# Gated state-space mixing layer followed by a soft mixture-of-experts layer

A Trainium2 kernel in raw Bass, and a series of changes to it. Each change is traced through the code, then its result is given.

After a setup phase, the kernel runs `PASSES` passes, each over two halves `j` of `BP` sequences. Each engine merges its visits for the two halves with `run`, sorted by `p + SKEW * j`, and half `j` uses `bank[4 * j]` to `bank[4 * j + 3]` and its own copy of each `two` buffer. An expert loop then takes two experts per trip into `eo`, and an output loop combines `eo` with `combT` and adds `x1tok`. Order between engines comes from hand-counted semaphores: `wait` asks for a count within pass `it`, and `wait_before` asks for everything from the passes before it. Nine pairs of semaphores carry `base=1` and are raised to 1 by `start_from_base`, while `eo_ps` and `eo_done` are raised to 1 by plain `sem_inc` calls.

## The inputs

The reference program's inputs, by name, type and shape:

~~~text
L0_attn_x: float32 [8, 256, 128]
L0_attn_norm_w: float32 [128]
L0_attn_in_proj_w: float32 [772, 128]
L0_attn_conv_w: float32 [256, 4]
L0_attn_conv_b: float32 [256]
L0_attn_A_log: float32 [4]
L0_attn_D: float32 [4]
L0_attn_dt_bias: float32 [4]
L0_attn_out_proj_w: float32 [128, 256]
L0_ffn_norm_gamma: float32 [128]
L0_ffn_slot_norm_gamma: float32 [128]
L0_ffn_slot_embeds: float32 [8, 64, 128]
L0_ffn_w1: float32 [8, 128, 512]
L0_ffn_b1: float32 [8, 512]
L0_ffn_w2: float32 [8, 512, 128]
L0_ffn_b2: float32 [8, 128]
L0_c: float32 [8, 128]
L0_wmod: float32 [128, 768]
~~~

## The kernel

This version passes the check below. Parts that the changes do not touch are left out, as marked.

~~~python
import concourse.bass as bass
from concourse import mybir
from contextlib import ExitStack
def kernel_body(
    nc: bass.Bass,
    x: bass.AP,
    norm_w: bass.AP,
    in_proj_w: bass.AP,
    conv_w: bass.AP,
    conv_b: bass.AP,
    A_log: bass.AP,
    D: bass.AP,
    dt_bias: bass.AP,
    out_proj_w: bass.AP,
    norm_gamma: bass.AP,
    slot_norm_gamma: bass.AP,
    slot_embeds: bass.AP,
    w1: bass.AP,
    b1: bass.AP,
    w2: bass.AP,
    b2: bass.AP,
    c: bass.AP,
    wmod: bass.AP,
    out: bass.AP,
):
    fp32, bf16, fp16 = mybir.dt.float32, mybir.dt.bfloat16, mybir.dt.float16
    ALU = mybir.AluOpType
    ACT = mybir.ActivationFunctionType
    AX = mybir.AxisListType
    B, L, DM = x.shape
    H = A_log.shape[0]
    DI = out_proj_w.shape[1]
    HD = DI // H
    TAPS = conv_w.shape[1]
    E, S, _ = slot_embeds.shape
    HID = w1.shape[2]
    P = 128
    CT = DI // P
    NT = L // P
    SL = E * S
    MT = SL // P
    HC = HID // P
    BP = 2
    TP = BP * NT
    W = BP * L
    LN_EPS, RMS_EPS, NORM_FLOOR = 1e-5, 1e-6, 1e-12
    ROWS = in_proj_w.shape[0]
    ROW_BLOCKS = ROWS // P
    Z0, X0, B0, C0 = 0, DI, 2 * DI, 2 * DI + P
    DT0 = 2 * DI + 2 * P
    SHIFT = 64.0
    ATANH_TERMS = [1.0 / k for k in range(15, 1, -2)]
    PART_ROW = 32
    ctx = ExitStack()
    with ctx:
        def sb(name, shape, dt=fp32):
            return ctx.enter_context(nc.sbuf_tensor(name, shape, dt))
        per_pass = {}
        base_value = {}
        def sem(name, count=1, base=0):
            per_pass[name] = count
            base_value[name] = base
            return name, [ctx.enter_context(nc.semaphore(f"{name}_{j}")) for j in range(2)]
        def wait(eng, s, j, it, k=None):
            name, sems = s
            n = per_pass[name]
            eng.wait_ge(sems[j], it * n + ((n if k is None else k) + base_value[name]))
        def hold(eng):
            eng.sem_inc(s_held, 1)
        def wait_before(eng, s, j, it):
            name, sems = s
            eng.wait_ge(sems[j], it * per_pass[name] + base_value[name])
        def start_from_base(eng, *names):
            for name, sems in names:
                for j in range(2):
                    eng.sem_inc(sems[j], base_value[name])
        s_held = ctx.enter_context(nc.semaphore("s_held"))
        ident = sb("ident", [P, P])
        ident_b = sb("ident_b", [P, P], bf16)
        ident_shift = sb("ident_shift", [P, P], fp16)
        neg_shift = sb("neg_shift", [P, P], fp16)
        ones_sq = sb("ones_sq", [P, P])
        neg_half = sb("neg_half", [P, TP])
        causal = sb("causal", [P, P])
        future = sb("future", [P, P], bf16)
        eo = sb("eo", [P, B, MT, P + 1])
        as_loaded = eo[:, :, :, :].rearrange("p b m d -> p (b m d)")
        w_nat = as_loaded[:, 0:ROW_BLOCKS * P].rearrange("p (n d) -> p n d", n=ROW_BLOCKS)
# ... lines 89 to 106 left out
        RC = RB2 + E
        RCB = RC + B
        RNW = RCB + CT
        RG, RSG = RNW + 1, RNW + 2
        VR = RSG + 1
# ... lines 112 to 119 left out
        sgn_r = sb("sgn_r", [B, P])
        slotsT = sb("slotsT", [P, E, B, S])
        x1tok = sb("x1tok", [P, B * NT, P])
        combT = sb("combT", [P, B, MT, L])
        def two(name, shape, dt=fp32):
            return [sb(f"{name}{j}", shape, dt) for j in range(2)]
        xin = two("xin", [P, TP, P])
        bst = two("bst", [P, TP, 6])
        mv = two("mv", [P, TP, 2])
        root = two("root", [P, TP])
        ms = two("ms", [P, TP])
        hh = two("hh", [P, TP, P])
        basis = two("basis", [P, TP, P])
        mods_bc = two("mods_bc", [P, BP, 5, P])
        xnT = two("xnT", [P, W])
        zsT = two("zsT", [P, CT, W])
        xcT = two("xcT", [P, CT, W])
        xhT = two("xhT", [P, CT, W])
        BT = two("BT", [P, W])
        CTr = two("CTr", [P, W])
        dv = two("dv", [P, 8, TP * H])
        Q = two("Q", [P, TP, P], bf16)
        ksm = two("ksm", [P, W], bf16)
        rsm = two("rsm", [P, H, W], bf16)
        gm = two("gm", [P, BP, 3, P])
# ... lines 145 to 156 left out
        bank = [ctx.enter_context(nc.psum_tensor(f"bank{i}", [P, 512], fp32)) for i in range(8)]
        s_in = ctx.enter_context(nc.semaphore("s_in"))
        s_in2 = ctx.enter_context(nc.semaphore("s_in2"))
        s_pool = ctx.enter_context(nc.semaphore("s_pool"))
        s_pe0 = ctx.enter_context(nc.semaphore("s_pe0"))
        s_dve0 = ctx.enter_context(nc.semaphore("s_dve0"))
        s_act0 = ctx.enter_context(nc.semaphore("s_act0"))
        s_ready = ctx.enter_context(nc.semaphore("s_ready"))
        s_mod = ctx.enter_context(nc.semaphore("s_mod"))
        s_eo_ones = ctx.enter_context(nc.semaphore("s_eo_ones"))
# ... lines 167 to 192 left out
        cum_ps = sem("cum_ps")
        parts_done = sem("parts_done")
        parts_ps = sem("parts_ps")
        ksm_done = sem("ksm_done")
        rsm_in = sem("rsm_in", 48)
        g_ps = sem("g_ps", 2)
        g_done = sem("g_done", 2)
        xht_ps = sem("xht_ps", 2)
        dtx_done = sem("dtx_done", 2)
        seg_ps = sem("seg_ps", 6)
        seg_done = sem("seg_done", 6)
        m_done = sem("m_done", 6)
        y_ps = sem("y_ps", 2, base=1)
        yg_done = sem("yg_done")
        o_ps = sem("o_ps")
        x1_done = sem("x1_done")
        lt_ps = sem("lt_ps", 4)
        lt_done = sem("lt_done", 4)
        diag_r_done = sem("diag_r_done", 2)
        ls_ps = sem("ls_ps", 4)
        diag_c_done = sem("diag_c_done", 2)
        disp_ps = sem("disp_ps", 4)
        comb_ps = sem("comb_ps", 4)
        disp_done = sem("disp_done", 4)
        comb_done = sem("comb_done", 4)
        slots_ps = sem("slots_ps", 4)
        slots_done = sem("slots_done", 2, base=1)
        slotsT_ps = sem("slotsT_ps", 2)
        slotsT_done = sem("slotsT_done", 2, base=1)
        DVE_STEPS = 36
        dve_own = sem("dve_own", DVE_STEPS)
        w1_sb = two("w1_sb", [P, HID])
        w2_sb = two("w2_sb", [P, HC, P])
        act_h = [zsT[0], zsT[1]], [xcT[0], xcT[1]]
        eoT = seg_e[0][:, 0:2, :].rearrange("p a (b e s) -> p (a b) e s", e=2, s=S)
        w1_in = sem("w1_in", 16)
        w2_in = sem("w2_in", 16)
        hid_ps = sem("hid_ps", HC)
        gelu_done = sem("gelu_done", HC, base=1)
        eoT_ps = sem("eoT_ps", base=1)
        eoT_done = sem("eoT_done", base=1)
        eo_ps = ctx.enter_context(nc.semaphore("eo_ps"))
        eo_done = ctx.enter_context(nc.semaphore("eo_done"))
        cb_done = sem("cb_done")
        comb_out_ps = sem("comb_out_ps", NT, base=1)
        y_out = sem("y_out", base=1)
        y_sent = sem("y_sent", 16, base=1)
        rden_done = sem("rden_done")
        rden = two("rden", [P, NT])
        cbuf = xhT
        yout = xin
        mod_dram = nc.dram_tensor("mod_dram", (B, 6 * P), fp32, kind="Internal").ap()
        PASSES = B // (2 * BP)
        SKEW = 6
        VV, NABS, EDT, U, U2, PP, DTH, WD = range(8)
        N_IN, N_IN2 = 16 * 11, 16 * (4 + H)
        POOL_ALL = 17 + 2
        SETUP_VEC = 1
        SETUP_SE = SETUP_VEC + MT
        SETUP_CS = SETUP_SE + 2
        def run(visits, it):
            for pos, j, f in sorted(((p + SKEW * j, j, n) for j in range(2) for n, (p, _) in enumerate(visits)),
                                    key=lambda v: (v[0], v[1], v[2])):
                visits[f][1](j, it)
        def tile_cols(t, n=P):
            return slice(t * n, t * n + n)
        block = ctx.enter_context(nc.Block())
        @block.sync
        def _(sp):
            x_v = x.rearrange("b (n p) d -> p (b n) d", p=P)
            start_from_base(sp, y_sent)
            out_v = out.rearrange("b (n p) d -> p (b n) d", p=P)
            def load_x(j, it):
                sp.dma_start(xin[j][:, :, :], x_v[:, bass.ds(it * 2 * TP + j * TP, TP), :]).then_inc(x_in[1][j], 16)
            for j in range(2):
                load_x(j, 0)
            vecs = [
                (RB1, E * HC, b1.rearrange("e (c p) -> (e c) p", p=P)),
                (RB2, E, b2),
                (RC, B, c),
                (RCB, CT, conv_b.rearrange("(c p) -> c p", p=P)),
                (RNW, 1, norm_w.rearrange("(o p) -> o p", o=1)),
                (RG, 1, norm_gamma.rearrange("(o p) -> o p", o=1)),
# ... lines 276 to 285 left out
            def send_parts(j, it):
                wait(sp, ksm_done, j, it)
                hold(sp)
                wait_before(sp, y_ps, j, it)
                hold(sp)
                for r in range(3):
                    sp.dma_start(
                        rsm[j][r:r + 1, :, :],
                        ksm[j][PART_ROW + H * r:PART_ROW + H * (r + 1), :],
                    ).then_inc(rsm_in[1][j], 16)
            def load_mods(j, it):
                for bi in range(BP):
                    sp.dma_start(mods_bc[j][:, bi, :, :].rearrange("p m d -> p (m d)"),
                                 mod_dram[bass.ds(it * 2 * BP + (j * BP + bi), 1), 0:5 * P].broadcast_to((P, 5 * P))
                                 ).then_inc(mods_in[1][j], 16)
# ... lines 301 to 305 left out
            def next_x(j, it):
                wait(sp, basis_done, j, it)
                hold(sp)
                load_x(j, it + 1)
            def next_mods(j, it):
                wait(sp, h_done, j, it, 2)
                hold(sp)
                load_mods(j, it + 1)
            SP_VISITS = [(12.56, send_parts)]
# ... lines 315 to 317 left out
            def load_w(j, it):
                sp.dma_start(w1_sb[j][:, :], w1[bass.ds(it * 2 + j, 1), :, :].rearrange("o d h -> d (o h)")
                             ).then_inc(w1_in[1][j], 16)
                sp.dma_start(w2_sb[j][:, :, :],
                             w2[bass.ds(it * 2 + j, 1), :, :].rearrange("o (c p) d -> p (o c) d", p=P)
                             ).then_inc(w2_in[1][j], 16)
            for j in range(2):
                load_w(j, 0)
            with sp.Fori(0, E // 2 - 1) as it:
                for j in range(2):
                    wait(sp, hid_ps, j, it)
                    hold(sp)
                    wait(sp, eoT_ps, j, it)
                    hold(sp)
                    load_w(j, it + 1)
            with sp.Fori(0, B // 2) as it:
                for j in range(2):
                    wait(sp, y_out, j, it)
                    hold(sp)
                    sp.dma_start(out_v[:, bass.ds((it * 2 + j) * NT, NT), :],
                                 yout[j][:, 0:NT, :]).then_inc(y_sent[1][j], 16)
            for j in range(2):
                wait(sp, y_sent, j, B // 2 - 1)
                hold(sp)
        @block.gpsimd
        def _(pool):
# ... lines 344 to 379 left out
            pool.wait_ge(s_act0, MT)
            nc.gpsimd.tensor_scalar(se_r[:, :], se_ss[:, :], NORM_FLOOR ** 2 / DM, None, ALU.max).then_inc(s_pool, 1)
            pool.wait_ge(s_pool, POOL_ALL + 1)
            nc.gpsimd.tensor_tensor(se_r[:, :], se_r[:, :], neg_half[:, 0:MT], ALU.pow).then_inc(s_pool, 1)
            pool.wait_ge(s_ready, 2)
            nc.gpsimd.memset(eo[:, :, :, P:P + 1], 1.0).then_inc(s_eo_ones, 1)
            def inverse_root(kind, n, src):
                def visit(j, it):
# ... lines 388 to 392 left out
                    nc.gpsimd.tensor_scalar(root[j][:, :], src(j), (LN_EPS, RMS_EPS, NORM_FLOOR ** 2 / DM)[kind], None,
                                            ALU.max if kind == 2 else ALU.add).then_inc(pool_own[1][j], 1)
                    wait(pool, pool_own, j, it, n + 1 + (n >= 2))
                    nc.gpsimd.tensor_tensor(root[j][:, :], root[j][:, :], neg_half[:, :], ALU.pow
                                            ).then_inc(root_done[1][j], 1)
                return visit
            def add_basis(j, it):
                wait(pool, h_done, j, it, 1)
                for bi in range(BP):
                    t = slice(bi * NT, (bi + 1) * NT)
                    q = nc.gpsimd.tensor_tensor(basis[j][:, t, :], hh[j][:, t, :],
                                                mods_bc[j][:, bi, 2, :].unsqueeze(1).broadcast_to((P, NT, P)), ALU.mult)
                q.then_inc(pool_own[1][j], 1)
                wait(pool, pool_own, j, it, 3)
                nc.gpsimd.tensor_tensor(basis[j][:, :, :], basis[j][:, :, :], xin[j][:, :, :], ALU.add
                                        ).then_inc(basis_done[1][j], 1)
            variances = lambda j: mv[j][:, :, 1]
            mean_squares = lambda j: ms[j][:, :]
            with pool.Fori(0, PASSES) as it:
                run([(0.5, inverse_root(0, 0, variances)), (2.5, inverse_root(1, 1, mean_squares)),
                     (3.5, add_basis), (28.5, inverse_root(0, 2, variances)),
                     (32.5, inverse_root(2, 3, mean_squares))], it)
        @block.tensor
        def _(pe):
            def mm(o, lhsT, rhs, start=True, stop=True):
                return nc.tensor.matmul(o, lhsT, rhs, start=start, stop=stop)
            start_from_base(pe, y_ps, eoT_ps, comb_out_ps)
            pe.sem_inc(eo_ps, 1)
            pe.wait_ge(s_pool, POOL_ALL)
            pe.wait_ge(s_in, N_IN)
            nc.tensor.transpose(bank[0][:, 0:VR], vec_nat[:, :], ident[0:VR, 0:VR]).then_inc(s_pe0, 1)
            for n in range(ROW_BLOCKS):
                q = nc.tensor.transpose(bank[1 + n // 4][:, tile_cols(n % 4)], w_nat[:, n, :], ident[:, :])
            q = nc.tensor.transpose(bank[3][:, 0:H], dt_nat[:, :], ident[0:H, 0:H])
            for k in range(CT):
                q = nc.tensor.transpose(bank[3][:, tile_cols(1 + k)], wo_nat[:, tile_cols(k)], ident[:, :])
            q.then_inc(s_pe0, 1)
            pe.wait_ge(s_dve0, SETUP_SE)
            for m in range(MT):
                q = nc.tensor.transpose(bank[4][:, tile_cols(m)], se_nat[:, m, :], ident[:, :])
# ... lines 433 to 439 left out
            def t_xn(layer):
                def visit(j, it):
                    wait(pe, xn_done, j, it, layer + 1)
                    if layer == 0:
                        wait_before(pe, slots_done, j, it)
                        wait_before(pe, slotsT_done, j, it)
                    for t in range(TP):
                        q = nc.tensor.transpose(bank[4 * j][:, tile_cols(t)], xn2tok[j][:, t, 0:P], ident[:, :])
                    q.then_inc(xnT_ps[1][j], 1)
                return visit
            def project1(j, it):
                b0, b1, b2, b3 = bank[4 * j:4 * j + 4]
                wait(pe, xnT_done, j, it, 1)
                for t in range(TP):
                    q = mm(b3[:, t * H:(t + 1) * H], xnT[j][:, tile_cols(t)], winT[:, DT0:ROWS])
                q.then_inc(dt_ps[1][j], 1)
                mm(b0[:, :], winT[:, X0:X0 + P], xnT[j][:, :]).then_inc(x_ps[1][j], 1)
                mm(b1[:, :], winT[:, X0 + P:X0 + 2 * P], xnT[j][:, :]).then_inc(x_ps[1][j], 1)
                mm(b2[:, :], winT[:, B0:B0 + P], xnT[j][:, :]).then_inc(bc_ps[1][j], 1)
            def project2(j, it):
                wait(pe, v_done, j, it)
                mm(bank[4 * j + 3][:, :], winT[:, C0:C0 + P], xnT[j][:, :]).then_inc(bc_ps[1][j], 1)
                wait(pe, bc_done, j, it, 1)
                mm(bank[4 * j + 2][:, :], winT[:, Z0:Z0 + P], xnT[j][:, :]).then_inc(z_ps[1][j], 1)
            def project3(j, it):
                wait(pe, bc_done, j, it, 2)
                mm(bank[4 * j + 3][:, :], winT[:, Z0 + P:Z0 + 2 * P], xnT[j][:, :]).then_inc(z_ps[1][j], 1)
            def scores(j, it):
                for bi in range(BP):
                    wait(pe, conv_done, j, it, bi + 1)
                    o = bank[4 * j + bi]
                    t0 = bi * L
                    mm(o[:, 0:L], BT[j][:, t0:t0 + P], CTr[j][:, t0:t0 + L])
                    mm(o[:, L:L + P], BT[j][:, t0 + P:t0 + L], CTr[j][:, t0 + P:t0 + L]).then_inc(g_ps[1][j], 1)
            def running_sums(j, it):
                wait(pe, w_done, j, it)
                wait(pe, zs_done, j, it, 1)
                o = bank[4 * j + 2]
                mm(o[:, 0:TP * H], causal[:, :], dv[j][:, WD, :], stop=False)
                w4 = dv[j][:, WD, :].rearrange("p (b n h) -> p b n h", b=BP, n=NT)
                o4 = o[:, 0:TP * H].rearrange("p (b n h) -> p b n h", b=BP, n=NT)
                mm(o4[:, :, 1, :], ones_sq[:, :], w4[:, :, 0, :], start=False).then_inc(cum_ps[1][j], 1)
            def part_rows(j, it):
                wait(pe, parts_done, j, it)
                o = bank[4 * j + 2][:, :].bitcast(bf16)
                for t in range(TP):
                    q = nc.tensor.transpose(o[:, tile_cols(t)], Q[j][:, t, :], ident_b[:, :])
                q.then_inc(parts_ps[1][j], 1)
# ... lines 488 to 519 left out
            def y_of(bi):
                def visit(j, it):
                    wait(pe, dtx_done, j, it, 2)
                    wait(pe, m_done, j, it, 3 * bi + 3)
                    for h in range(H):
                        o = bank[4 * j + h // 2][(h % 2) * HD:(h % 2 + 1) * HD, bi * L:(bi + 1) * L]
                        mm(o, dtx[j][:, bi * NT, h * HD:(h + 1) * HD],
                           seg_m[j][:, h // 2, (h % 2) * L:(h % 2 + 1) * L], stop=False)
                        q = mm(o[:, P:L], dtx[j][:, bi * NT + 1, h * HD:(h + 1) * HD],
                               seg_m[j][:, 2, tile_cols(h)], start=False)
                    q.then_inc(y_ps[1][j], 1)
                return visit
            def project_out(j, it):
                wait(pe, yg_done, j, it)
                wait(pe, seg_done, j, it, 6)
                for t in range(TP):
                    for k in range(CT):
                        q = mm(bank[4 * j + 2][:, tile_cols(t)], xhT[j][:, k, tile_cols(t)], woT[:, k, :],
                               start=k == 0, stop=k == CT - 1)
                q.then_inc(o_ps[1][j], 1)
            def logits(bi):
                def visit(j, it):
                    wait(pe, xnT_done, j, it, 2)
                    if bi:
                        wait(pe, slots_done, j, it, bi)
                    for n in range(NT):
                        mm(bank[4 * j + n][:, :], xnT[j][:, tile_cols(bi * NT + n)],
                           snT[:, :]).then_inc(lt_ps[1][j], 1)
                return visit
            def t_logits(bi):
                def visit(j, it):
                    if bi:
                        wait(pe, slotsT_done, j, it, bi)
                    wait(pe, lt_done, j, it, 2 * bi + 2)
                    for m in range(MT):
# ... lines 555 to 577 left out
            def fill_slots(bi):
                def visit(j, it):
                    wait(pe, disp_done, j, it, 2 * bi + 2)
                    for m in range(MT):
                        o = bank[4 * j + m // 2][:, (m % 2) * (P + 1):(m % 2 + 1) * (P + 1)]
                        for n in range(NT):
                            q = mm(o, e_disp[j][:, n, tile_cols(m)], xn2tok[j][:, bi * NT + n, :],
                                   start=n == 0, stop=n == NT - 1)
                        if m % 2:
                            q.then_inc(slots_ps[1][j], 1)
                return visit
            def t_slots(bi):
                def visit(j, it):
                    wait(pe, slots_done, j, it, bi + 1)
                    wait(pe, comb_done, j, it, 2 * bi + 2)
                    for m in range(MT):
                        q = nc.tensor.transpose(bank[4 * j + 2][:, tile_cols(m)], slots[j][:, m, :], ident[:, :])
                    q.then_inc(slotsT_ps[1][j], 1)
                return visit
# ... lines 597 to 607 left out
            for j in range(2):
                wait(pe, slotsT_done, j, PASSES - 1)
            with pe.Fori(0, E // 2) as it:
                for j in range(2):
                    wait(pe, w1_in, j, it)
                    for k in range(HC):
                        if j == 0:
                            wait_before(pe, gelu_done, 1, it)
                        else:
                            wait(pe, gelu_done, 0, it, k + 1)
                        mm(bank[k][:, :], w1_sb[j][:, tile_cols(k)],
                           slotsT[:, bass.ds(it * 2 + j, 1), :, :].rearrange("p e b s -> p (e b s)")
                           ).then_inc(hid_ps[1][j], 1)
                for j in range(2):
                    wait(pe, w2_in, j, it)
                    wait(pe, gelu_done, j, it)
                    wait_before(pe, eoT_done, j, it)
                    for k in range(HC):
                        q = mm(bank[4 + j][:, :], w2_sb[j][:, k, :], act_h[j][k // 2][:, k % 2, :],
                               start=k == 0, stop=k == HC - 1)
                    q.then_inc(eoT_ps[1][j], 1)
                for j in range(2):
                    wait(pe, eoT_done, j, it)
                pe.wait_ge(eo_done, it * 2 + 1)
                for b in range(B):
                    q = nc.tensor.transpose(bank[6 + b // 4][:, tile_cols(b % 4)],
                                            eoT[:, b, :, :].rearrange("p e s -> p (e s)"), ident[:, :])
                    if b % 4 == 3:
                        q.then_inc(eo_ps, 1)
            pe.wait_ge(eo_done, E + 1)
            pe.wait_ge(s_eo_ones, 1)
            with pe.Fori(0, B // 2) as it:
                for j in range(2):
                    wait(pe, cb_done, j, it)
                    wait_before(pe, y_out, j, it)
                    for n in range(NT):
                        for m in range(MT):
                            q = mm(bank[2 * j + n][:, 0:P + 1], cbuf[j][:, m // 2, (m % 2) * L + n * P:(m % 2) * L + n * P + P],
                                   eo[:, bass.ds(it * 2 + j, 1), m, :].rearrange("p b d -> p (b d)"),
                                   start=m == 0, stop=m == MT - 1)
                        q.then_inc(comb_out_ps[1][j], 1)
        @block.scalar
        def _(act):
            A = nc.scalar.activation
            start_from_base(act, slotsT_done, gelu_done)
            act.sem_inc(eo_done, 1)
            nc.scalar.preload_act_table(ACT.Exp)
            act.wait_ge(s_in, N_IN)
            for m in range(MT):
                A(se_sq[:, :], se_nat[:, m, :], ACT.Square, scale=float(DM) ** -0.5, accum_out=se_ss[:, m:m + 1]).then_inc(s_act0, 1)
                act.wait_ge(s_act0, m + 1)
            act.wait_ge(s_in2, N_IN2)
            A(expA_t[:, :], expA_row[:, :], ACT.Exp).then_inc(s_act0, 1)
            act.wait_ge(s_dve0, SETUP_VEC)
            A(cs_t[:, :], vecT[:, RC:RC + B], ACT.Tanh, scale=0.5).then_inc(s_act0, 1)
            act.wait_ge(s_ready, 1)
            def mods(j, it, bi):
                return bass.ds(it * 2 * BP + j * BP + bi, 1)
            def mean_squares(layer):
                def visit(j, it):
                    wait(act, h_done, j, it, layer + 1)
                    for t in range(TP):
                        q = A(xn2tok[j][:, t, 0:P], hh[j][:, t, :], ACT.Square, scale=float(DM) ** -0.5,
                              accum_out=ms[j][:, t:t + 1])
                    q.then_inc(ms_done[1][j], 1)
                return visit
            def copy_xnT(layer):
                def visit(j, it):
                    wait(act, xnT_ps, j, it, layer + 1)
                    A(xnT[j][:, :], bank[4 * j][:, :], ACT.Copy).then_inc(xnT_done[1][j], 1)
                return visit
            def first_tap(j, it):
                for k in range(CT):
                    wait(act, x_ps, j, it, k + 1)
                    A(xcT[j][:, k, :], bank[4 * j + k][:, :], ACT.Identity, bias=vecT[:, RCB + k:RCB + k + 1],
                      scale=convw[:, k, TAPS - 1:TAPS]).then_inc(tap0_done[1][j], 1)
                wait(act, bc_ps, j, it, 1)
                A(BT[j][:, :], bank[4 * j + 2][:, :], ACT.Copy).then_inc(bc_done[1][j], 1)
            def exp_dt(j, it):
                wait(act, nabs_done, j, it)
                A(dv[j][:, EDT, :], dv[j][:, NABS, :], ACT.Exp).then_inc(edt_done[1][j], 1)
            def copy_c(j, it):
                wait(act, bc_ps, j, it, 2)
                A(CTr[j][:, :], bank[4 * j + 3][:, :], ACT.Copy).then_inc(bc_done[1][j], 1)
            def tanh_xz(k):
                def visit(j, it):
                    wait(act, z_ps, j, it, k + 1)
                    A(zsT[j][:, k, :], bank[4 * j + 2 + k][:, :], ACT.Tanh, scale=0.5).then_inc(zt_done[1][j], 1)
                    wait(act, conv_done, j, it, k + 1)
                    A(xhT[j][:, k, :], xcT[j][:, k, :], ACT.Tanh, scale=0.5).then_inc(xt_done[1][j], 1)
                return visit
            def copy_scores(j, it):
                for bi in range(BP):
                    wait(act, g_ps, j, it, bi + 1)
                    A(gm[j][:, bi, :, :].rearrange("p n t -> p (n t)"), bank[4 * j + bi][:, 0:3 * P], ACT.Copy
                      ).then_inc(g_done[1][j], 1)
            def copy_parts(j, it):
                wait(act, parts_ps, j, it)
                A(ksm[j][:, :], bank[4 * j + 2][:, :].bitcast(bf16)[:, 0:W], ACT.Copy).then_inc(ksm_done[1][j], 1)
            def decay(f):
                def visit(j, it):
                    wait(act, seg_ps, j, it, f + 1)
                    if f >= 3:
                        wait(act, m_done, j, it, f - 2)
                    A(seg_e[j][:, f % 3, :], bank[4 * j + 2 + f % 2][:, :], ACT.Exp).then_inc(seg_done[1][j], 1)
                return visit
            def copy_logits(bi):
                def visit(j, it):
                    for n in range(NT):
                        wait(act, lt_ps, j, it, 2 * bi + n + 1)
                        A(lt_sb[j][:, n, :], bank[4 * j + n][:, :], ACT.Copy).then_inc(lt_done[1][j], 1)
                return visit
            def exps(bi):
                def visit(j, it):
                    for n in range(NT):
                        wait(act, disp_ps, j, it, 2 * bi + n + 1)
                        A(e_disp[j][:, n, :], bank[4 * j + n][:, :], ACT.Exp).then_inc(disp_done[1][j], 1)
                    for m2 in range(2):
                        wait(act, comb_ps, j, it, 2 * bi + m2 + 1)
                        A(combT[:, mods(j, it, bi), 2 * m2:2 * m2 + 2, :].rearrange("p b m t -> p (b m t)"),
                          bank[4 * j + 2 + m2][:, :], ACT.Exp).then_inc(comb_done[1][j], 1)
                return visit
            def copy_slotsT(bi):
                def visit(j, it):
                    wait(act, slotsT_ps, j, it, bi + 1)
                    A(slotsT[:, :, mods(j, it, bi), :].rearrange("p e b s -> p e (b s)"),
                      bank[4 * j + 2][:, :].rearrange("p (e s) -> p e s", e=E),
                      ACT.Identity, scale=vecT[:, RG:RG + 1]).then_inc(slotsT_done[1][j], 1)
                return visit
            visits = [(2, mean_squares(0)), (4, copy_xnT(0)), (6, first_tap), (7, exp_dt), (8, copy_c),
# ... lines 738 to 740 left out
            for bi in range(BP):
                o = 9 * bi
                visits += [(36.1 + o, copy_logits(bi)), (40 + o, exps(bi)), (43.5 + o, copy_slotsT(bi))]
            with act.Fori(0, PASSES) as it:
                run(visits, it)
            with act.Fori(0, E // 2) as it:
                for j in range(2):
                    for k in range(HC):
                        wait(act, hid_ps, j, it, k + 1)
                        wait_before(act, eoT_ps, j, it)
                        A(act_h[j][k // 2][:, k % 2, :], bank[k][:, :], ACT.Gelu,
                          bias=vecT[:, bass.ds(it * 2 * HC + (RB1 + j * HC + k), 1)]).then_inc(gelu_done[1][j], 1)
                for g in range(2):
                    act.wait_ge(eo_ps, it * 2 + (g + 2))
                    A(eo[:, 4 * g:4 * g + 4, bass.ds(it, 1), 0:P].rearrange("p b m d -> p b (m d)"),
                      bank[6 + g][:, :].rearrange("p (b d) -> p b d", b=4), ACT.Copy).then_inc(eo_done, 1)
        @block.vector
        def _(dve):
            V = nc.vector
            start_from_base(dve, slots_done, eoT_done, y_out)
            n0 = [0]
            def step0(q):
                n0[0] += 1
                q.then_inc(s_dve0, 1)
                dve.wait_ge(s_dve0, n0[0])
            dve.wait_ge(s_pe0, 1)
            step0(V.tensor_copy(vecT[:, :], bank[0][:, 0:VR]))
            assert n0[0] == SETUP_VEC
            dve.wait_ge(s_pool, POOL_ALL + 2)
            for m in range(MT):
                step0(V.tensor_scalar(se_nat[:, m, :], se_nat[:, m, :], se_r[:, m:m + 1], None, ALU.mult))
            assert n0[0] == SETUP_SE
            dve.wait_ge(s_act0, MT + 2)
            step0(V.scalar_tensor_tensor(cs[:, :], cs_t[:, :], 1.0, vecT[:, RC:RC + B], ALU.add, ALU.mult))
            step0(V.tensor_scalar(cs[:, :], cs[:, :], 0.5, None, ALU.mult))
            assert n0[0] == SETUP_CS
            dve.wait_ge(s_pe0, 2)
# ... lines 778 to 793 left out
            for g, sg in ((mod_rows[:, 2, :], sgn_r[:, :]), (gbT[:, :], sgn_T[:, :])):
# ... lines 795 to 798 left out
                step0(V.tensor_tensor(g, g, sg, ALU.mult))
            dve.sem_inc(s_ready, 2)
            count = [0, 0]
            def step(j, it, q):
                count[j] += 1
                q.then_inc(dve_own[1][j], 1)
                wait(dve, dve_own, j, it, count[j])
            def x1_tile(j, it, t, n=1):
                return x1tok[:, bass.ds(it * 2 * TP + (j * TP + t), n), :]
            def layer_input(layer, j, it, t):
                if layer == 0:
                    return xin[j][:, t, :]
                return x1_tile(j, it, t).rearrange("p t d -> p (t d)")
            def statistics(layer):
                def visit(j, it):
                    if layer == 0:
                        count[j] = 0
                        wait(dve, x_in, j, it)
                    hold(dve)
                    for t in range(TP):
                        q = V.bn_stats(bst[j][:, t, :], layer_input(layer, j, it, t))
                    step(j, it, q)
                    hold(dve)
                    for t in range(TP):
                        q = V.bn_aggr(mv[j][:, t, :], bst[j][:, t, :])
                    q.then_inc(var_done[1][j], 1)
                return visit
            def modulate(layer):
                def visit(j, it):
                    wait(dve, root_done, j, it, 2 * layer + 1)
                    for t in range(TP):
# ... lines 830 to 841 left out
            def unit(layer):
                def visit(j, it):
                    wait(dve, root_done, j, it, 2 * layer + 2)
                    for t in range(TP):
                        q = V.tensor_scalar(xn2tok[j][:, t, 0:P], hh[j][:, t, :], root[j][:, t:t + 1], None, ALU.mult)
                    q.then_inc(xn_done[1][j], 1)
                return visit
# ... lines 849 to 888 left out
            def silus(k):
                def visit(j, it):
                    wait(dve, zt_done, j, it, k + 1)
                    V.scalar_tensor_tensor(zsT[j][:, k, :], zsT[j][:, k, :], 1.0, bank[4 * j + 2 + k][:, :],
                                           ALU.add, ALU.mult).then_inc(zs_done[1][j], 1)
                    wait(dve, xt_done, j, it, k + 1)
                    V.scalar_tensor_tensor(xhT[j][:, k, :], xhT[j][:, k, :], 1.0, xcT[j][:, k, :],
                                           ALU.add, ALU.mult).then_inc(xh_done[1][j], 1)
                return visit
# ... lines 898 to 901 left out
                def part(i):
                    return Q[j][:, :, PART_ROW + i * H:PART_ROW + (i + 1) * H]
# ... lines 904 to 908 left out
            def dt_times_x(j, it):
                for bi in range(BP):
                    wait(dve, xht_ps, j, it, bi + 1)
                    V.tensor_tensor(
                        dtx[j][:, bi * NT:(bi + 1) * NT, :].rearrange("p t (h d) -> p (t h) d", h=H),
                        bank[4 * j + bi][:, :].rearrange("p (g d) -> p g d", d=HD),
                        dv[j][:, DTH, bi * NT * H:(bi + 1) * NT * H].unsqueeze(2).broadcast_to((P, NT * H, HD)),
                        ALU.mult).then_inc(dtx_done[1][j], 1)
            def weigh(f):
                def visit(j, it):
                    bi, g = divmod(f, 3)
                    wait(dve, seg_done, j, it, f + 1)
                    if f >= 3:
                        wait(dve, y_ps, j, it, 1)
                    if g < 2:
                        n, s = 2, gm[j][:, bi, 0:2, :].rearrange("p n t -> p (n t)")
# ... lines 925 to 931 left out
            def gate(j, it):
                wait(dve, y_ps, j, it)
                for k in range(CT):
                    q = V.scalar_tensor_tensor(xhT[j][:, k, :], xhT[j][:, k, :], d_half[:, k:k + 1],
                                               bank[4 * j + k][:, :], ALU.mult, ALU.add)
                step(j, it, q)
                V.tensor_tensor(xhT[j][:, :, :], xhT[j][:, :, :], zsT[j][:, :, :], ALU.mult
                                ).then_inc(yg_done[1][j], 1)
# ... lines 940 to 950 left out
            def token_max(bi):
                def visit(j, it):
                    wait(dve, lt_done, j, it, 2 * bi + 2)
                    step(j, it, V.reduce_max(rmax[j][:, :], lt_sb[j][:, :, :], AX.X))
                    V.tensor_tensor(diag_r[j][:, :, :], ident_shift[:, :].unsqueeze(1).broadcast_to((P, NT, P)),
                                    rmax[j][:, :].unsqueeze(2).broadcast_to((P, NT, P)), ALU.mult
                                    ).then_inc(diag_r_done[1][j], 1)
                return visit
            def slot_max(bi):
                def visit(j, it):
                    for m2 in range(2):
                        wait(dve, ls_ps, j, it, 2 * bi + m2 + 1)
                        q = V.reduce_max(cmax[j][:, 2 * m2:2 * m2 + 2],
                                         bank[4 * j + 2 + m2][:, :].rearrange("p (m t) -> p m t", m=2), AX.X)
                    step(j, it, q)
                    V.tensor_tensor(diag_c[j][:, :, :], ident_shift[:, :].unsqueeze(1).broadcast_to((P, MT, P)),
                                    cmax[j][:, :].unsqueeze(2).broadcast_to((P, MT, P)), ALU.mult
                                    ).then_inc(diag_c_done[1][j], 1)
                return visit
            def norm_slots(bi):
                def visit(j, it):
# ... lines 972 to 976 left out
                    for m2 in range(2):
                        q = V.tensor_tensor(slots[j][:, 2 * m2:2 * m2 + 2, :], ps[m2][:, :, 0:P],
                                            rcs[j][:, 2 * m2:2 * m2 + 2].unsqueeze(2).broadcast_to((P, 2, P)), ALU.mult)
                    q.then_inc(slots_done[1][j], 1)
                return visit
            visits = [(0, statistics(0)), (1, modulate(0)), (3, unit(0)), (6, dt_in), (7, conv(0)),
                      (8, softplus), (9, conv(1)), (10, silus(0)), (10.8, silus(1)),
                      (12, parts), (13, dt_times_x),
                      (16, weigh(0)), (16.1, weigh(1)), (18, weigh(2)), (20, weigh(3)), (21, weigh(4)), (22.5, weigh(5)),
                      (25, gate), (27, x1), (28, statistics(1)),
                      (31, modulate(1)), (33, unit(1))]
            for bi in range(BP):
                o = 9 * bi
                visits += [(37 + o, token_max(bi)), (38 + o, slot_max(bi)), (42 + o, norm_slots(bi))]
            with dve.Fori(0, PASSES) as it:
                run(visits, it)
            assert count == [DVE_STEPS] * 2, count
            with dve.Fori(0, E // 2) as it:
                for j in range(2):
                    wait(dve, eoT_ps, j, it)
                    dve.wait_ge(eo_ps, it * 2 + 1)
                    V.scalar_tensor_tensor(eoT[:, :, j, :], bank[4 + j][:, :].rearrange("p (b s) -> p b s", b=B),
                                           vecT[:, bass.ds(it * 2 + (RB2 + j), 1)],
                                           gbT[:, :].unsqueeze(2).broadcast_to((P, B, S)), ALU.add, ALU.mult
                                           ).then_inc(eoT_done[1][j], 1)
            with dve.Fori(0, B // 2) as it:
                for j in range(2):
                    wait_before(dve, comb_out_ps, j, it)
                    V.tensor_copy(cbuf[j][:, :, :].rearrange("p a b -> p (a b)"),
                                  combT[:, bass.ds(it * 2 + j, 1), :, :].rearrange("p b m t -> p (b m t)")
                                  ).then_inc(cb_done[1][j], 1)
                for j in range(2):
                    wait_before(dve, y_sent, j, it)
                    for n in range(NT):
                        wait(dve, comb_out_ps, j, it, n + 1)
                        ps = bank[2 * j + n]
                        q = V.reciprocal(rden[j][:, n:n + 1], ps[:, P:P + 1])
                    q.then_inc(rden_done[1][j], 1)
                    wait(dve, rden_done, j, it)
                    for n in range(NT):
                        q = V.scalar_tensor_tensor(yout[j][:, n, :], bank[2 * j + n][:, 0:P], rden[j][:, n:n + 1],
                                                   x1tok[:, bass.ds(it * 2 * NT + (j * NT + n), 1), :]
                                                   .rearrange("p t d -> p (t d)"), ALU.mult, ALU.add)
                    q.then_inc(y_out[1][j], 1)
_INS = ["L0_attn_x", "L0_attn_norm_w", "L0_attn_in_proj_w", "L0_attn_conv_w", "L0_attn_conv_b", "L0_attn_A_log",
        "L0_attn_D", "L0_attn_dt_bias", "L0_attn_out_proj_w", "L0_ffn_norm_gamma", "L0_ffn_slot_norm_gamma",
        "L0_ffn_slot_embeds", "L0_ffn_w1", "L0_ffn_b1", "L0_ffn_w2", "L0_ffn_b2", "L0_c", "L0_wmod"]
def kernel(**inputs):
# ... lines 1025 to 1030 left out
    for name in _INS:
        a = _np.ascontiguousarray(inputs[name])
        arrays[f"in_{name}_dram"] = a
        args.append(nc.dram_tensor(f"in_{name}_dram", a.shape, _mybir.dt.from_np(a.dtype), kind="ExternalInput").ap())
    shape = inputs["L0_attn_x"].shape
    args.append(nc.dram_tensor("out_0_dram", shape, _mybir.dt.float32, kind="ExternalOutput").ap())
# ... lines 1037 to 1040 left out
~~~

## The check

Each version is built for the chip and then run in the instruction-level simulator with its race detector on. The run must end, and the outputs must be finite and agree with the reference within bounds. A version can fail by a data race (a PSUM bank conflict among them), a semaphore race, a deadlock, NaN or inf, wrong values, a read of memory that it has not written, or a refusal by the build. The simulator fills memory that was never written with NaN and refuses most reads of bytes that still belong to an earlier tile.

## Change 1, to the kernel above

~~~diff
--- before.py
+++ after.py
@@ -64,16 +64,12 @@
         def wait(eng, s, j, it, k=None):
             name, sems = s
             n = per_pass[name]
-            eng.wait_ge(sems[j], it * n + ((n if k is None else k) + base_value[name]))
+            eng.wait_ge(sems[j], it * n + (n if k is None else k))
         def hold(eng):
             eng.sem_inc(s_held, 1)
         def wait_before(eng, s, j, it):
             name, sems = s
-            eng.wait_ge(sems[j], it * per_pass[name] + base_value[name])
-        def start_from_base(eng, *names):
-            for name, sems in names:
-                for j in range(2):
-                    eng.sem_inc(sems[j], base_value[name])
+            eng.wait_ge(sems[j], it * per_pass[name])
         s_held = ctx.enter_context(nc.semaphore("s_held"))
         ident = sb("ident", [P, P])
         ident_b = sb("ident_b", [P, P], bf16)
@@ -202,7 +198,7 @@
         seg_ps = sem("seg_ps", 6)
         seg_done = sem("seg_done", 6)
         m_done = sem("m_done", 6)
-        y_ps = sem("y_ps", 2, base=1)
+        y_ps = sem("y_ps", 2)
         yg_done = sem("yg_done")
         o_ps = sem("o_ps")
         x1_done = sem("x1_done")
@@ -216,9 +212,9 @@
         disp_done = sem("disp_done", 4)
         comb_done = sem("comb_done", 4)
         slots_ps = sem("slots_ps", 4)
-        slots_done = sem("slots_done", 2, base=1)
+        slots_done = sem("slots_done", 2)
         slotsT_ps = sem("slotsT_ps", 2)
-        slotsT_done = sem("slotsT_done", 2, base=1)
+        slotsT_done = sem("slotsT_done", 2)
         DVE_STEPS = 36
         dve_own = sem("dve_own", DVE_STEPS)
         w1_sb = two("w1_sb", [P, HID])
@@ -228,22 +224,22 @@
         w1_in = sem("w1_in", 16)
         w2_in = sem("w2_in", 16)
         hid_ps = sem("hid_ps", HC)
-        gelu_done = sem("gelu_done", HC, base=1)
-        eoT_ps = sem("eoT_ps", base=1)
-        eoT_done = sem("eoT_done", base=1)
+        gelu_done = sem("gelu_done", HC)
+        eoT_ps = sem("eoT_ps")
+        eoT_done = sem("eoT_done")
         eo_ps = ctx.enter_context(nc.semaphore("eo_ps"))
         eo_done = ctx.enter_context(nc.semaphore("eo_done"))
         cb_done = sem("cb_done")
-        comb_out_ps = sem("comb_out_ps", NT, base=1)
-        y_out = sem("y_out", base=1)
-        y_sent = sem("y_sent", 16, base=1)
+        comb_out_ps = sem("comb_out_ps", NT)
+        y_out = sem("y_out")
+        y_sent = sem("y_sent", 16)
         rden_done = sem("rden_done")
         rden = two("rden", [P, NT])
         cbuf = xhT
         yout = xin
         mod_dram = nc.dram_tensor("mod_dram", (B, 6 * P), fp32, kind="Internal").ap()
         PASSES = B // (2 * BP)
-        SKEW = 6
+        SKEW = 14
         VV, NABS, EDT, U, U2, PP, DTH, WD = range(8)
         N_IN, N_IN2 = 16 * 11, 16 * (4 + H)
         POOL_ALL = 17 + 2
@@ -260,7 +256,6 @@
         @block.sync
         def _(sp):
             x_v = x.rearrange("b (n p) d -> p (b n) d", p=P)
-            start_from_base(sp, y_sent)
             out_v = out.rearrange("b (n p) d -> p (b n) d", p=P)
             def load_x(j, it):
                 sp.dma_start(xin[j][:, :, :], x_v[:, bass.ds(it * 2 * TP + j * TP, TP), :]).then_inc(x_in[1][j], 16)
@@ -416,8 +411,6 @@
         def _(pe):
             def mm(o, lhsT, rhs, start=True, stop=True):
                 return nc.tensor.matmul(o, lhsT, rhs, start=start, stop=stop)
-            start_from_base(pe, y_ps, eoT_ps, comb_out_ps)
-            pe.sem_inc(eo_ps, 1)
             pe.wait_ge(s_pool, POOL_ALL)
             pe.wait_ge(s_in, N_IN)
             nc.tensor.transpose(bank[0][:, 0:VR], vec_nat[:, :], ident[0:VR, 0:VR]).then_inc(s_pe0, 1)
@@ -628,13 +621,13 @@
                     q.then_inc(eoT_ps[1][j], 1)
                 for j in range(2):
                     wait(pe, eoT_done, j, it)
-                pe.wait_ge(eo_done, it * 2 + 1)
+                pe.wait_ge(eo_done, it * 2)
                 for b in range(B):
                     q = nc.tensor.transpose(bank[6 + b // 4][:, tile_cols(b % 4)],
                                             eoT[:, b, :, :].rearrange("p e s -> p (e s)"), ident[:, :])
                     if b % 4 == 3:
                         q.then_inc(eo_ps, 1)
-            pe.wait_ge(eo_done, E + 1)
+            pe.wait_ge(eo_done, E)
             pe.wait_ge(s_eo_ones, 1)
             with pe.Fori(0, B // 2) as it:
                 for j in range(2):
@@ -649,8 +642,6 @@
         @block.scalar
         def _(act):
             A = nc.scalar.activation
-            start_from_base(act, slotsT_done, gelu_done)
-            act.sem_inc(eo_done, 1)
             nc.scalar.preload_act_table(ACT.Exp)
             act.wait_ge(s_in, N_IN)
             for m in range(MT):
@@ -751,13 +742,12 @@
                         A(act_h[j][k // 2][:, k % 2, :], bank[k][:, :], ACT.Gelu,
                           bias=vecT[:, bass.ds(it * 2 * HC + (RB1 + j * HC + k), 1)]).then_inc(gelu_done[1][j], 1)
                 for g in range(2):
-                    act.wait_ge(eo_ps, it * 2 + (g + 2))
+                    act.wait_ge(eo_ps, it * 2 + g + 1)
                     A(eo[:, 4 * g:4 * g + 4, bass.ds(it, 1), 0:P].rearrange("p b m d -> p b (m d)"),
                       bank[6 + g][:, :].rearrange("p (b d) -> p b d", b=4), ACT.Copy).then_inc(eo_done, 1)
         @block.vector
         def _(dve):
             V = nc.vector
-            start_from_base(dve, slots_done, eoT_done, y_out)
             n0 = [0]
             def step0(q):
                 n0[0] += 1
@@ -814,7 +804,6 @@
                     if layer == 0:
                         count[j] = 0
                         wait(dve, x_in, j, it)
-                    hold(dve)
                     for t in range(TP):
                         q = V.bn_stats(bst[j][:, t, :], layer_input(layer, j, it, t))
                     step(j, it, q)
@@ -994,7 +983,7 @@
             with dve.Fori(0, E // 2) as it:
                 for j in range(2):
                     wait(dve, eoT_ps, j, it)
-                    dve.wait_ge(eo_ps, it * 2 + 1)
+                    dve.wait_ge(eo_ps, it * 2)
                     V.scalar_tensor_tensor(eoT[:, :, j, :], bank[4 + j][:, :].rearrange("p (b s) -> p b s", b=B),
                                            vecT[:, bass.ds(it * 2 + (RB2 + j), 1)],
                                            gbT[:, :].unsqueeze(2).broadcast_to((P, B, S)), ALU.add, ALU.mult
~~~

The change starts every semaphore at zero by dropping the bases from `sem` calls, waits and `start_from_base`, sets `SKEW` to 14, and removes the first `hold(dve)` in `statistics`. Two things are to be checked: whether every threshold, those on `eo_ps` and `eo_done` included, still counts exactly the increments it needs, and whether `bn_stats` still starts only after its input and `bst[j]` are ready.

The nine names that lose `base=1`, from `y_ps` to `y_sent`, are the nine in the deleted `start_from_base` calls, and `wait` and `wait_before` ask one less for each. Every such wait needs the same real increments: `wait_before(dve, y_sent, j, it)` asks `it * 16`, all earlier stores. `eo_ps` gains 2 per iteration, after the transposes into `bank[6]` and `bank[7]`, so `it * 2 + g + 1` is the one for `bank[6 + g]`, and the vector engine's `it * 2` covers earlier reads of `eoT`. `eo_done` gains 2 copies per iteration; `it * 2` frees both banks and `E` is `2 * (E // 2)`.

`hold(dve)` increments `s_held`. The Trainium skill's page on PSUM says a sequencer increment waits only for dispatch, so it fenced no data. For layer 0, `wait(dve, x_in, j, it)` still stands before `bn_stats`. For layer 1, `statistics` prints no wait on `x1`, whose lines are left out; since the kernel above passes and `hold` fenced no data, the order of the `x1tok` write before `bn_stats` rests on something else, which the diff does not touch. Before `bst[j]` is rewritten, a `modulate` waits for `root_done`, computed from the `mv[j]` that `bn_aggr` made of it.

`SKEW = 14` shifts every `j = 1` position alike on all engines, and the printed visits wait on the semaphores of their own `j`, so a wait that pointed to an earlier position still does.

Verdict: it passes the check.

Result: the version passed the check.

## Change 2, to the kernel above

~~~diff
--- before.py
+++ after.py
@@ -243,7 +243,7 @@
         yout = xin
         mod_dram = nc.dram_tensor("mod_dram", (B, 6 * P), fp32, kind="Internal").ap()
         PASSES = B // (2 * BP)
-        SKEW = 6
+        SKEW = 14
         VV, NABS, EDT, U, U2, PP, DTH, WD = range(8)
         N_IN, N_IN2 = 16 * 11, 16 * (4 + H)
         POOL_ALL = 17 + 2
@@ -260,7 +260,6 @@
         @block.sync
         def _(sp):
             x_v = x.rearrange("b (n p) d -> p (b n) d", p=P)
-            start_from_base(sp, y_sent)
             out_v = out.rearrange("b (n p) d -> p (b n) d", p=P)
             def load_x(j, it):
                 sp.dma_start(xin[j][:, :, :], x_v[:, bass.ds(it * 2 * TP + j * TP, TP), :]).then_inc(x_in[1][j], 16)
~~~

The change sets `SKEW` to 14 instead of 6 and removes the call `start_from_base(sp, y_sent)` from the sync block. Two things are to be checked: whether the visit orders that `run` builds with the new `SKEW` leave no cycle of waits between engines, and whether `y_sent` can reach the value that `wait_before(dve, y_sent, j, it)` asks for in the first iteration.

`run` sorts visits by `p + SKEW * j`, with one position scale for all engines. Within a half the waits run up that scale: `inverse_root(0, 0, variances)` at 0.5, `modulate(0)` at 1, `mean_squares(0)` at 2, Pool again at 2.5, `unit(0)` at 3. These visits wait on the semaphores of their own `j`, so 14 is added to both ends of each wait of half 1 and it still points to an earlier visit. The lag closes no circle.

`y_sent` keeps `base=1`, but nothing adds that 1 once `start_from_base(sp, y_sent)` is gone, so it starts at 0. In the output loop at `it = 0`, `wait_before(dve, y_sent, j, it)` asks for `0 * 16 + 1 = 1`. The store that adds 16 stands on SP behind `wait(sp, y_out, j, it)`, which asks for `0 + 1 + 1 = 2`. `y_out` has 1 from the vector engine's `start_from_base`; its second comes from the last write of `yout[0]`, behind the vector engine's own wait. Each engine waits for the other, and no output is stored.

Verdict: it deadlocks.

Result: the version deadlocked.

~~~text
DeadlockException: Deadlock detected!
simulate(): machine quiescent with 5 timeline(s) still parked — deadlock:
  Core 0: DVE waits for SP, SP waits for DVE.
  The program has branches, so an instruction said to be still to come may never run.
  Core 0: DVE is stuck at I-2007 (RegisterAlu, just before kernel.py:1012): y_sent_0 (Sem242) is 0 and must be >= 1. SP I-181 (DMACopy, kernel.py:336) would add 16, but comes 2 instructions after I-172, where SP is stuck.
  Core 0: SP is stuck at I-172 (EventSemaphore, just before kernel.py:336): y_out_0 (Sem240) is 1 and must be >= 2. DVE I-2026 (TensorScalarPtr, kernel.py:1016) would add 1, but comes 8 instructions after I-2007, where DVE is stuck.
[cut]
~~~

## Change 3, to the kernel above

~~~diff
--- before.py
+++ after.py
@@ -751,13 +751,12 @@
                         A(act_h[j][k // 2][:, k % 2, :], bank[k][:, :], ACT.Gelu,
                           bias=vecT[:, bass.ds(it * 2 * HC + (RB1 + j * HC + k), 1)]).then_inc(gelu_done[1][j], 1)
                 for g in range(2):
-                    act.wait_ge(eo_ps, it * 2 + (g + 2))
+                    act.wait_ge(eo_ps, it * 2 + g + 1)
                     A(eo[:, 4 * g:4 * g + 4, bass.ds(it, 1), 0:P].rearrange("p b m d -> p b (m d)"),
                       bank[6 + g][:, :].rearrange("p (b d) -> p b d", b=4), ACT.Copy).then_inc(eo_done, 1)
         @block.vector
         def _(dve):
             V = nc.vector
-            start_from_base(dve, slots_done, eoT_done, y_out)
             n0 = [0]
             def step0(q):
                 n0[0] += 1
~~~

The change lowers the scalar engine's threshold on `eo_ps` from `it * 2 + (g + 2)` to `it * 2 + g + 1` and removes the vector engine's `start_from_base` call for `slots_done`, `eoT_done` and `y_out`. Two things are to be checked: whether the `eo_ps` wait still covers the transposes into `bank[6 + g]`, and whether the first-iteration waits on those three semaphores can be met.

`pe.sem_inc(eo_ps, 1)` stays, so `eo_ps` begins at 1 and the transposes add 2 per iteration. At `it = 0`, `g = 0` the scalar engine asks for 1, which is met with no transpose done. At `g = 1` it asks for 2, which the transposes into `bank[6]` meet while it reads `bank[7]`. The wait no longer covers its bank. That is a race, but it lies in the expert loop, behind the pass loop.

The three semaphores keep `base=1` and start at 0. In the first pass `t_xn(0)` issues `wait_before(pe, slots_done, j, it)`, which asks for `0 * 2 + 1 = 1`. The vector engine adds to `slots_done` in `norm_slots`, at position 42. Ahead of it, `token_max(0)` at 37 waits for `lt_done`, which `copy_logits` gives after `lt_ps`, which `logits` gives after two counts of `xnT_done`. `copy_xnT` gives those after `xnT_ps`, which is the increment at the end of `t_xn`. `project1` waits for `xnT_done` as well, so `dt_ps` and `x_ps` stay at 0, and the vector engine stops before 37 already, at the first visit that needs what they announce. PE waits for the vector engine and the vector engine for PE.

Verdict: it deadlocks.

Result: the version deadlocked.

~~~text
DeadlockException: Deadlock detected!
simulate(): machine quiescent with 9 timeline(s) still parked — deadlock:
  Core 0: DVE waits for PE, PE waits for DVE.
  The program has branches, so an instruction said to be still to come may never run.
  Core 0: DVE is stuck at I-1441 (TensorTensor, kernel.py:851): dt_ps_0 (Sem132) is 0 and must be >= 1. PE I-369 (Matmult, kernel.py:418) would add 1, but comes 8 instructions after I-360, where PE is stuck.
  Core 0: PE is stuck at I-360 (EventSemaphore, just before kernel.py:447): slots_done_0 (Sem214) is 0 and must be >= 1. DVE I-1881 (TensorTensor, kernel.py:977) would add 1, but comes 226 instructions after I-1441, where DVE is stuck; 1 more instruction would add to it.
[cut]
~~~

## Change 4, on top of change 1

~~~diff
--- before.py
+++ after.py
@@ -56,10 +56,8 @@
         def sb(name, shape, dt=fp32):
             return ctx.enter_context(nc.sbuf_tensor(name, shape, dt))
         per_pass = {}
-        base_value = {}
-        def sem(name, count=1, base=0):
+        def sem(name, count=1):
             per_pass[name] = count
-            base_value[name] = base
             return name, [ctx.enter_context(nc.semaphore(f"{name}_{j}")) for j in range(2)]
         def wait(eng, s, j, it, k=None):
             name, sems = s
@@ -125,6 +123,7 @@
         root = two("root", [P, TP])
         ms = two("ms", [P, TP])
         hh = two("hh", [P, TP, P])
+        sq_junk = two("sq_junk", [P, P])
         basis = two("basis", [P, TP, P])
         mods_bc = two("mods_bc", [P, BP, 5, P])
         xnT = two("xnT", [P, W])
@@ -242,7 +241,7 @@
         SKEW = 14
         VV, NABS, EDT, U, U2, PP, DTH, WD = range(8)
         N_IN, N_IN2 = 16 * 11, 16 * (4 + H)
-        POOL_ALL = 17 + 2
+        POOL_ALL = 18 + 2
         SETUP_VEC = 1
         SETUP_SE = SETUP_VEC + MT
         SETUP_CS = SETUP_SE + 2
~~~

The change removes `base_value` and the `base` parameter of `sem`, allocates the buffer pair `sq_junk`, and raises `POOL_ALL` from 17 + 2 to 18 + 2. Two things are to be checked: whether no remaining `sem` call or wait uses `base` or `base_value`, and whether the setup increments of `s_pool` add up to what each wait on `POOL_ALL`, `POOL_ALL + 1` and `POOL_ALL + 2` expects.

In the version it starts from, `wait` asks for `it * n + (n if k is None else k)` and `wait_before` for `it * per_pass[name]`; neither reads `base_value`. The nine names that carried `base=1` are declared without it. Dropping the parameter moves no threshold, and `sq_junk` only reserves two `[P, P]` buffers.

`POOL_ALL` was 19. Pool's `tensor_scalar` into `se_r` then made the 20th increment of `s_pool`, matching `POOL_ALL + 1`, and the `ALU.pow` the 21st, matching the vector engine's `POOL_ALL + 2` before it multiplies by `se_r`. In a race-free version these fit exactly 19 earlier increments: with fewer, Pool could not pass its wait, and with more, the vector engine could read `se_r` before the `ALU.pow`.

The diff adds no increment. `POOL_ALL + 1` is now 21, while the count after `tensor_scalar` is 20. The 21st belongs to the `ALU.pow`, which stands behind that very wait. Pool waits for its own next instruction, its pass loop never begins, and the vector engine's wait for 22 is out of reach.

Verdict: it deadlocks.

Result: the version deadlocked.

~~~text
DeadlockException: Deadlock detected!
simulate(): machine quiescent with 19 timeline(s) still parked — deadlock:
  Core 0: PL waits for an instruction of its own.
  The program has branches, so an instruction said to be still to come may never run.
  Core 0: PL is stuck at I-235 (TensorTenso
~~~
